# Second pass (batch norm, residual add, row layer norm): new order of the per-group stages on the Scalar and Vector engines

A Trainium2 kernel in raw Bass, reviewed for correctness before it was run.

## The reference

~~~python
import numpy as np
import jax
import jax.numpy as jnp
def _softmax(x, axis=-1):
    return jax.nn.softmax(x, axis=axis)
def _gelu(x):
    return jax.nn.gelu(x, approximate=True)
def _silu(x):
    return jax.nn.silu(x)
def _sigmoid(x):
    return jax.nn.sigmoid(x)
def _layernorm(x, axis=-1, eps=1e-05):
    m = jnp.mean(x, axis=axis, keepdims=True)
    v = jnp.var(x, axis=axis, keepdims=True)
    return (x - m) / jnp.sqrt(v + eps)
def _scatter_add(tgt, idx, src, axis=0):
    return tgt.at[idx].add(src)
def _segment_sum(src, seg, n):
    return jax.ops.segment_sum(src, seg, n)
kernel_name = 'mk_gnn_resnorm_d1_gnn_r32_ecaa13'
def setup_inputs(seed: int=0):
    np.random.seed(seed)
    _w = jnp.asarray
    def _rec_inputs():
        import jax
        import jax.numpy as jnp
        _gk = jax.random.key(seed)
        x = -7.329e-05 + 0.9999 * jax.random.normal(jax.random.fold_in(_gk, 1), (50000, 512), jnp.float32)
        _s = jax.random.randint(jax.random.fold_in(_gk, 2), (12500,), 0, 50000, jnp.int32)
        _d = jax.random.randint(jax.random.fold_in(_gk, 3), (12500,), 0, 50000, jnp.int32)
        _loop = jnp.arange(50000, dtype=jnp.int32)
        src = jnp.concatenate([_s, _d, _loop])
        dst = jnp.concatenate([_d, _s, _loop])
        _o = jnp.argsort(dst, stable=True)
        src = src[_o]
        dst = dst[_o]
        return (x, src, dst)
    x, src, dst = _rec_inputs()
    def _L0_gnn_setup():
        import jax, jax.numpy as jnp
        import numpy as np
        N = 3125
        E = 25000
        D_IN = 512
        D_OUT = 512
        EPS = 1e-05
        key = jax.random.key(seed)
        k = jax.random.split(key, 7)
        x = jax.random.normal(k[0], (N, D_IN), dtype=jnp.float32)
        edge_index = jax.random.randint(k[1], (2, E), 0, N, dtype=jnp.int64)
        W_l = jax.random.normal(k[2], (D_OUT, D_IN), dtype=jnp.float32) * 0.02
        b_l = jnp.zeros((D_OUT,), dtype=jnp.float32)
        W_r = jax.random.normal(k[3], (D_OUT, D_IN), dtype=jnp.float32) * 0.02
        gamma = jnp.ones((D_OUT,), dtype=jnp.float32)
        beta = jnp.zeros((D_OUT,), dtype=jnp.float32)
        return {'x': x, 'edge_index': edge_index, 'W_l': W_l, 'b_l': b_l, 'W_r': W_r, 'gamma': gamma, 'beta': beta}
    _L0_gnn_all = _L0_gnn_setup()
    _L0_gnn_in = {k: v for k, v in _L0_gnn_all.items() if k in ('W_l', 'b_l', 'W_r', 'gamma', 'beta')}
    del _L0_gnn_all
    return {'x': x, 'src': src, 'dst': dst, 'L0_gnn_W_l': _L0_gnn_in['W_l'], 'L0_gnn_b_l': _L0_gnn_in['b_l'], 'L0_gnn_W_r': _L0_gnn_in['W_r'], 'L0_gnn_gamma': _L0_gnn_in['gamma'], 'L0_gnn_beta': _L0_gnn_in['beta']}
def reference(x, src, dst, L0_gnn_W_l, L0_gnn_b_l, L0_gnn_W_r, L0_gnn_gamma, L0_gnn_beta):
    import jax
    import jax.numpy as jnp
    def _L0_gnn_ref(x, edge_index, W_l, b_l, W_r, gamma, beta):
        import jax, jax.numpy as jnp
        import numpy as np
        N = 3125
        E = 25000
        D_IN = 512
        D_OUT = 512
        EPS = 1e-05
        n = x.shape[0]
        src, dst = (edge_index[0], edge_index[1])
        summed = jax.ops.segment_sum(x[src], dst, num_segments=n)
        cnt = jax.ops.segment_sum(jnp.ones((src.shape[0],), x.dtype), dst, num_segments=n)
        aggr = summed / jnp.maximum(cnt, 1.0)[:, None]
        h = aggr @ W_l.T + b_l + x @ W_r.T
        mu = jnp.mean(h, axis=0)
        var = jnp.mean(jnp.square(h - mu), axis=0)
        h_norm = (h - mu) * jax.lax.rsqrt(var + EPS) * gamma + beta
        return jax.nn.relu(h_norm)
    edge_index = jnp.stack([src, dst])
    x = _layernorm(x + _L0_gnn_ref(x, edge_index, L0_gnn_W_l, L0_gnn_b_l, L0_gnn_W_r, L0_gnn_gamma, L0_gnn_beta), axis=-1)
    return x
_drawn_inputs = setup_inputs
def setup_inputs(seed=0):
    import zlib
    import numpy as np
    out = dict(_drawn_inputs(seed))
    spreads = {'L0_gnn_b_l': (0.0, 0.1), 'L0_gnn_gamma': (1.0, 0.2), 'L0_gnn_beta': (0.0, 0.1)}
    factors = {}
    for name, (base, spread) in spreads.items():
        noise = np.random.default_rng([zlib.crc32(name.encode()), seed]).standard_normal(out[name].shape)
        drawn = base * np.exp(spread * noise) if base else spread * noise
        out[name] = jnp.asarray(drawn.astype(out[name].dtype))
    for name, factor in factors.items():
        out[name] = (out[name] * factor).astype(out[name].dtype)
    return out
~~~

## The kernel before

This version passed the check below.

Parts that the change does not touch are left out, as marked.

~~~python
from contextlib import ExitStack
import concourse.bass as bass
from concourse import mybir
ALU = mybir.AluOpType
ACT = mybir.ActivationFunctionType
AX = mybir.AxisListType
F32 = mybir.dt.float32
F32R = mybir.dt.float32r
BF16 = mybir.dt.bfloat16
I32 = mybir.dt.int32
U32 = mybir.dt.uint32
P = 128
GT = 4
GR = GT * P
WIN = 3
LOOP = 2 * GT
H2 = 4
EPS = 1e-5
def largest_divisor(n, most):
    return max(k for k in range(1, most + 1) if n % k == 0)
def kernel_body(
    nc, x, src, dst, w_l, b_l, w_r, gamma, beta, out
):
    N, D = x.shape
    E = src.shape[0]
    KC = D // P
    TILES = -(-N // P)
    GROUPS = -(-TILES // GT)
    LAST_ROWS = N - (TILES - 1) * P
    EB = largest_divisor(E, P)
    NB = E // EB
    BP = largest_divisor(NB, P)
    BC = NB // BP
    PAIRS = (GROUPS - 1) // 2
    ROUNDS2 = (GROUPS - 1) // H2
    REST = LOOP * PAIRS
    EMPTY = 1 << 16
    assert D == KC * P and KC == GT and N < EMPTY and TILES <= 512
    assert WIN * EB >= P
    assert REST + 7 >= TILES and REST + LOOP >= GROUPS * GT - GT + 1 and PAIRS >= 1
    def rows_of(i):
        return LAST_ROWS if isinstance(i, int) and i == TILES - 1 else P
    def exists(i):
        return not isinstance(i, int) or 0 <= i < TILES
    CW = D + 8
    sum_dram = nc.dram_tensor("sum_scratch", (N, CW), F32).ap()
    mean_dram = nc.dram_tensor("mean_scratch", (N, D), F32).ap()
    h_dram = nc.dram_tensor("h_scratch", (GROUPS, P, KC, GR), F32).ap()
    def x_group(g):
        return x[bass.ds(g * GR, GR), :].rearrange("(t p) f -> p t f", p=P)
    with ExitStack() as ctx:
        def sem(name):
            return ctx.enter_context(nc.semaphore(name))
        def allocator(stack):
            return lambda name, shape, dt: stack.enter_context(nc.sbuf_tensor(name, shape, dt))
        sb = allocator(ctx)
        def ps(name, shape, dt=F32):
            return ctx.enter_context(nc.psum_tensor(name, shape, dt))
# ... lines 59 to 65 left out
        tri = sb("tri", [P, P], BF16)
        stats = sb("stats", [P, KC, GROUPS, 6], F32)
        vec = sb("vec", [P, 3, KC], F32)
        bn_mv = sb("bn_mv", [P, KC, 2], F32)
# ... lines 70 to 220 left out
        s_sd = sem("deviation_ready")
        s_rs = sem("inverse_ready")
        s_oa = sem("normalised_by_act")
        s_od = sem("normalised_by_dve")
# ... lines 225 to 227 left out
        def _(sp):
# ... lines 229 to 265 left out
            def load_x(g, b):
                if isinstance(g, int) and (g + 1) * GR > N:
# ... lines 268 to 271 left out
                    sp.dma_start(xs[0:LAST_ROWS, b, full], x[N - LAST_ROWS:N, :]).then_inc(s_xp, 16)
                else:
                    sp.dma_start(xs[:, b], x_group(g)).then_inc(s_x[b], 16)
            def group(g, b, after):
# ... lines 276 to 285 left out
            if PAIRS > 1:
                with sp.Fori(0, PAIRS - 1) as q:
                    for b in range(2):
                        group(2 * q + b, b, True)
            for g in range(2 * PAIRS - 2, GROUPS):
                group(g, g % 2, g + 2 < GROUPS)
            def load2(g, b):
                sp.dma_start(h2[:, b], h_dram[g]).then_inc(s_h2[b], 16)
                if isinstance(g, int) and (g + 1) * GR > N:
# ... lines 295 to 297 left out
                    sp.dma_start(x2[0:LAST_ROWS, b, full], x[N - LAST_ROWS:N, :]).then_inc(s_x2p, 16)
                else:
                    sp.dma_start(x2[:, b], x_group(g)).then_inc(s_x2[b], 16)
            def store2(g, b):
                if isinstance(g, int) and (g + 1) * GR > N:
# ... lines 303 to 307 left out
                    sp.dma_start(out[N - LAST_ROWS:N, :], o2[0:LAST_ROWS, b, full]).then_inc(s_os[b], 16)
                else:
                    sp.wait_ge(s_oa, 2 * g + 2)
                    sp.wait_ge(s_od, 2 * g + 2)
# ... lines 312 to 314 left out
            for g in range(H2):
                load2(g, g)
            rounds2 = (GROUPS - 1 - H2) // H2
            if rounds2 > 0:
                with sp.Fori(0, rounds2) as q:
                    for k in range(H2):
                        store2(H2 * q + k, k % 2)
                        load2(H2 * q + (k + H2), k)
            for g in range(H2 * max(rounds2, 0), GROUPS):
                store2(g, g % 2)
                if g + H2 < GROUPS:
                    load2(g + H2, g % H2)
            for b in range(2):
                stores = len(range(b, GROUPS, 2)) + (b == (GROUPS - 1) % 2)
                sp.wait_ge(s_os[b], 16 * stores)
        @block.tensor
        def _(pe):
# ... lines 332 to 346 left out
            for j in range(WIN):
                pe.wait_ge(s_p0, 2 + j)
                if j == 0:
                    pe.wait_ge(s_wl, 2 * KC)
                else:
                    pe.wait_ge(s_wu, j)
                for a in range(4):
# ... lines 354 to 374 left out
            def fill_slots(base, c):
                i = base + c
                b = c % 2
                pe.wait_ge(s_hot, i + 1)
                if not (isinstance(i, int) and i == 0):
                    pe.wait_ge(s_is, 4 * i - 3)
                for j in range(WIN):
# ... lines 382 to 387 left out
            def sum_rows(base, c):
# ... lines 389 to 391 left out
                pe.wait_ge(s_idx, i + 1)
                if not (isinstance(i, int) and i == 0):
                    pe.wait_ge(s_aggr, i)
                pe.matmul(pagg[:], spread[:, c % 4, :], rows_hi[:, b, :], start=True, stop=False)
                pe.matmul(pagg[:], spread[:, c % 4, :], rows_lo[:, b, :], start=False, stop=True).then_inc(s_agg, 1)
            def transpose_x(base, c):
# ... lines 398 to 400 left out
                if n < P:
                    pe.wait_ge(s_xp, 16)
                if not (isinstance(i, int) and i == 0):
                    pe.wait_ge(s_xl, i)
                for kc in range(KC):
                    last = pe.transpose(pxT[:, kc, 0:n], xs[0:n, b, t, kc * P:(kc + 1) * P], ident[0:n, 0:n])
                last.then_inc(s_xtr, 1)
            def transpose_aggr(base, c):
                i = base + c
                n = rows_of(i)
                pe.wait_ge(s_aggr, i + 1)
                if not (isinstance(i, int) and i == 0):
                    pe.wait_ge(s_al, i)
                for kc in range(KC):
                    last = pe.transpose(paT[:, kc, 0:n], aggr[0:n, c % 2, kc * P:(kc + 1) * P], ident[0:n, 0:n])
                last.then_inc(s_atr, 1)
            def product(base, c, m, hi, lo, first):
# ... lines 418 to 420 left out
                if isinstance(base, int):
                    cols = min(GR, N - (u // GT) * GR)
                for kc in range(KC):
                    for part, side in (("hi", hi), ("hi", lo), ("lo", hi)):
                        done = not first and kc == KC - 1 and part == "lo"
                        last = pe.matmul(ph[fc][:, 0:cols], wT[m, part][:, kc, fc * P:(fc + 1) * P],
                                         side[:, b, kc, 0:cols],
                                         start=first and kc == 0 and part == "hi" and side is hi, stop=done)
                return last
            def slot(base, c, main):
# ... lines 431 to 438 left out
                if isinstance(ready, int):
                    ready = min(ready, TILES)
                if main:
                    pe.wait_ge(s_hc, u + 1)
# ... lines 443 to 453 left out
            with pe.Fori(0, PAIRS) as q:
                for c in range(LOOP):
                    slot(LOOP * q, c, True)
            for c in range(GROUPS * GT - REST):
                slot(REST, c, True)
            def back(g, b, cols):
                for t in range(-(-cols // P)):
                    n = min(P, cols - t * P)
                    if t == 0:
                        pe.wait_ge(s_relu, GT * g + GT)
                    if not isinstance(g, int) or g > 0:
                        pe.wait_ge(s_y, GT * g + t - 3)
                    for fc in range(KC):
# ... lines 467 to 470 left out
            with pe.Fori(1, PAIRS) as q:
                for b in range(2):
                    back(2 * q + b, b, GR)
            for g in range(2 * PAIRS, GROUPS):
                back(g, g % 2, min(GR, N - g * GR))
        @block.scalar
        def _(act):
            for n in range(2 * KC):
                act.wait_ge(s_wT, n + 1)
                act.activation(wT["lr"[n // KC], "hi"][:, n % KC, :], ph[n % 4][:], ACT.Copy).then_inc(s_wh, 1)
            act.sem_inc(s_hc, 4)
            act.sem_inc(s_stfree, 2)
            act.wait_ge(s_tab, 1)
            act.wait_ge(s_vec, 48)
            def self_share(base, c):
                i = base + c
                b, t, n = c // GT % 2, c % GT, rows_of(i)
                act.wait_ge(s_x[b], 2 * base + 16 * (c // LOOP) + 16)
                if n < P:
                    act.wait_ge(s_xp, 16)
                act.wait_ge(s_is, 4 * i + 4)
                if not (isinstance(i, int) and i < 2):
                    act.wait_ge(s_aggr, i - 1)
                act.activation(x_self[0:n, c % 2, :], xs[0:n, b, t, :], ACT.Copy,
                               scale=ct[0:n, c % 4, 7:8]).then_inc(s_xself, 1)
            def hi_of(base, c, bank, ready, side, done):
                i = base + c
                b, t, n = c // GT % 2, c % GT, rows_of(i)
                act.wait_ge(ready, i + 1)
                if not (isinstance(i, int) and i < LOOP):
                    act.wait_ge(s_main, GT * (c // GT) + base - GT)
                act.activation(side[:, b, :, t * P:t * P + n], bank[:, :, 0:n], ACT.Copy).then_inc(done, 1)
            def rows_high(base, c):
                i = base + c
                if isinstance(i, int):
                    act.wait_ge(s_gat[c % 2], 16 * (i // 2 + 1))
                else:
                    act.wait_ge(s_gat[c % 2], 8 * base + 16 * (c // 2 + 1))
                if not (isinstance(i, int) and i < 2):
                    act.wait_ge(s_agg, i - 1)
                act.activation(rows_hi[:, c % 2, :], rows[:, c % 2, :], ACT.Copy).then_inc(s_gh, 1)
            def copy_h(base, c):
                u = base + c
                b, fc = c // GT % 2, c % GT
                cols = min(GR, N - (u // GT) * GR) if isinstance(base, int) else GR
                act.wait_ge(s_main, u + 1)
                if fc == 0:
                    g1 = c // GT + (base // GT if isinstance(base, int) else q2[0])
                    act.wait_ge(s_stfree, g1 + 1)
                    act.wait_ge(s_bn, GT * g1 + GT)
                act.activation(h_out[:, b, fc, 0:cols], ph[fc][:, 0:cols], ACT.Identity,
                               bias=vec[:, 0, fc:fc + 1]).then_inc(s_hc, 1)
            q2 = [0]
            def slot(base, c, main):
                if exists(base + c + 5):
                    self_share(base, c + 5)
                if exists(base + c + 4):
                    hi_of(base, c + 4, pxT, s_xtr, xT_hi, s_xh)
                    hi_of(base, c + 4, paT, s_atr, aT_hi, s_ah)
                if exists(base + c + 6):
                    rows_high(base, c + 6)
                if main:
                    copy_h(base, c)
            for c in range(-8, 0):
                slot(0, c, False)
            with act.Fori(0, PAIRS) as q:
                q2[0] = 2 * q
                for c in range(LOOP):
                    slot(LOOP * q, c, True)
            for c in range(GROUPS * GT - REST):
                slot(REST, c, True)
            act.wait_ge(s_bnv, 1)
            act.activation(bn_t[:, 0, :], bn_mv[:, :, 1], ACT.Sqrt, bias=eps_c[:]).then_inc(s_bns, 1)
            act.wait_ge(s_bnr, 1)
            def relu(g, k, loaded, cols):
                b = k % 2
                act.wait_ge(s_h2[k % H2], loaded)
                if not isinstance(g, int) or g >= 2:
                    act.wait_ge(s_t2, GT * g - GT)
                for fc in range(KC):
                    act.activation(r2[:, b, fc, 0:cols], h2[:, k % H2, fc, 0:cols], ACT.Relu,
                                   bias=bn_bias[:, fc:fc + 1], scale=bn_scale[:, fc:fc + 1]).then_inc(s_relu, 1)
            def root(g, k):
                b = k % 2
                act.wait_ge(s_m2, GT * g + GT)
                act.activation(sd2[:, b, :, 0], mv2[:, b, :, 1], ACT.Sqrt, bias=eps_c[:]).then_inc(s_sd, 1)
            def normalise(g, k):
                b = k % 2
                act.wait_ge(s_rs, 2 * g + 2)
                if not isinstance(g, int) or g >= 2:
                    act.wait_ge(s_os[b], 8 * (g - b))
                for t in range(2):
                    act.activation(o2[:, b, t, :], x2[:, k % H2, t, :], ACT.Identity, bias=nm2[:, b, t, :],
                                   scale=rs2[:, b, t, :]).then_inc(s_oa, 1)
            def step2(g, k, loaded):
                if not isinstance(g, int) or g < GROUPS:
                    relu(g, k, loaded, min(GR, N - g * GR) if isinstance(g, int) else GR)
                if not isinstance(g, int) or g > 0:
                    root(g - 1, k + 1)
                    normalise(g - 1, k - 1)
            for g in range(H2):
                step2(g, g, 16)
            if ROUNDS2 > 1:
                with act.Fori(1, ROUNDS2) as q:
                    for k in range(H2):
                        step2(H2 * q + k, k, 16 * q + 16)
            for g in range(H2 * max(ROUNDS2, 1), GROUPS + 1):
                step2(g, g, 16 * (g // H2) + 16)
        @block.vector
        def _(dve):
            steps = {s_pv: 0, s_gv: 0}
            def link(ins, s=s_pv):
                steps[s] += 1
                ins.then_inc(s, 1)
                dve.wait_ge(s, steps[s])
            dve.memset(eps_c[:], EPS)
            dve.memset(vals[:, :, :, 3:4], 1.0)
            dve.memset(ones_f[:], 1.0)
            dve.wait_ge(s_ends, 32)
            dve.wait_ge(s_const, 2)
            dve.tensor_copy(last_f[:], ends[:, 1, :, EB - 1])
            link(dve.tensor_scalar(part_i[:, 0], ends[:, 1], 1, None, ALU.add))
            link(dve.tensor_scalar(part_i[:, 2], part_i[:, 0], 8, None, ALU.logical_shift_right))
            link(dve.tensor_scalar(part_i[:, 3], part_i[:, 0], 255, None, ALU.bitwise_and))
            link(dve.tensor_scalar(part_i[:, 0], ends[:, 0], 8, None, ALU.logical_shift_right))
            link(dve.tensor_scalar(part_i[:, 1], ends[:, 0], 255, None, ALU.bitwise_and))
            link(dve.tensor_copy(part_b[:], part_i[:]))
            for c in range(BC):
                last = dve.tensor_scalar(before[:, c, :], d128[0:BP, :], last_f[:, c:c + 1], None, ALU.is_gt)
            last.then_inc(s_p0, 1)
            for n in range(2 * KC):
                dve.wait_ge(s_wh, n + 1)
                w = "lr"[n // KC]
                dve.tensor_tensor(wT[w, "lo"][:, n % KC, :], ph[n % 4][:], wT[w, "hi"][:, n % KC, :].bitcast(F32),
                                  ALU.subtract).then_inc(s_wl, 1)
            dve.wait_ge(s_first, 1)
            link(dve.tensor_copy(first_b[:], pslot[:, 0:TILES]))
            for j in range(WIN):
                for c in range(BC):
                    last = dve.tensor_scalar(pick[:, j, c, :], first_b[0:BP, :], block_id[0:BP, c, j:j + 1], None,
                                             ALU.is_equal)
                last.then_inc(s_p0, 1)
            a = slice(0, EB)
            for j in range(WIN):
                dve.wait_ge(s_win, j + 1)
                sh, slo, dh, dlo = (ph[k][a, 0:TILES] for k in range(4))
                dve.tensor_scalar(vals[a, j, 0:TILES, 0], sh, 256.0, None, ALU.subtract)
                dve.tensor_copy(vals[a, j, 0:TILES, 1], slo)
                dve.tensor_copy(tmp[a, 1], dlo)
                link(dve.tensor_scalar(tmp[a, 0], slo, 1.0, None, ALU.add))
                dve.scalar_tensor_tensor(tmp[a, 2], sh, 256.0, tmp[a, 0], ALU.mult, ALU.add)
                dve.scalar_tensor_tensor(tmp[a, 3], dh, 256.0, tmp[a, 1], ALU.mult, ALU.add).then_inc(s_wu, 1)
                dve.wait_ge(s_wu, j + 1)
                link(dve.tensor_tensor(tmp[a, 4], tmp[a, 2], tmp[a, 3], ALU.is_equal))
                dve.tensor_copy(vals[a, j, 0:TILES, 4], tmp[a, 4])
                link(dve.tensor_tensor(dl[a, j, 0:TILES], tmp[a, 3], d128_1[a, :], ALU.subtract))
                link(dve.tensor_scalar(tmp[a, 0], dl[a, j, 0:TILES], 0.0, None, ALU.is_ge))
                link(dve.scalar_tensor_tensor(in_tile[a, j, :], dl[a, j, 0:TILES], float(P), tmp[a, 0], ALU.is_lt, ALU.mult))
                dve.tensor_scalar(vals[a, j, 0:TILES, 2], dl[a, j, 0:TILES], float(P), None, ALU.subtract)
                last = dve.scalar_tensor_tensor(member[a, j, :], tmp[a, 4], 0.5, in_tile[a, j, :], ALU.is_lt, ALU.mult)
            last.then_inc(s_p0, 1)
            dve.wait_ge(s_rank, 1)
            for j in range(WIN):
                last = dve.scalar_tensor_tensor(slot1[a, j, 0:TILES], ph[j][a, 0:TILES], 1.0, member[a, j, :],
                                                ALU.add, ALU.mult)
            link(last)
            link(dve.tensor_reduce(covered[a, 0:1], in_tile[a], AX.XY, ALU.add))
            link(dve.tensor_scalar(in_tile[a], slot1[a, :, 0:TILES], float(P), None, ALU.is_gt))
            link(dve.tensor_reduce(covered[a, 1:2], in_tile[a], AX.XY, ALU.add))
            dve.tensor_tensor(covered[a, 0:1], covered[a, 0:1], covered[a, 1:2], ALU.subtract).then_inc(s_cov, 1)
            dve.wait_ge(s_covs, 1)
            link(dve.tensor_scalar(left_f[0:1, :], pslot[0:1, 0:1], -1.0, float(E), ALU.mult, ALU.add))
            dve.tensor_copy(left_over[0:1, :], left_f[0:1, :]).then_inc(s_flag, 1)
            dve.wait_ge(s_flag, 1)
            with dve.If(dve.value_load(left_over[0:1, 0:1], min_val=0, max_val=E) > 0):
                link(dve.memset(e_x[:], 1.0), s_gv)
                dve.memset(e_sum[:], 0.0).then_inc(s_zero, 1)
                with dve.Fori(0, NB) as n:
                    dve.wait_ge(s_sl, 48 * n + 48)
                    dve.tensor_copy(e_row_f[a, 0:EB], e_row[a, 0:EB])
                    dve.tensor_copy(e_dst_f[a], e_dst[a]).then_inc(s_eq, 1)
                    dve.wait_ge(s_eq, 3 * n + 1)
                    dve.tensor_scalar(same[a, 0:EB], e_row_f[a, 0:EB], e_dst_f[a], None, ALU.is_equal).then_inc(s_eq, 1)
                    dve.wait_ge(s_eq, 3 * n + 2)
                    dve.scalar_tensor_tensor(earlier[a, 0:EB], iota_0[a, 0:EB], part_no[a], same[a, 0:EB],
                                             ALU.is_lt, ALU.mult).then_inc(s_eq, 1)
                    dve.wait_ge(s_eq, 3 * n + 3)
                    dve.tensor_reduce(repeated[a], earlier[a, 0:EB], AX.X, ALU.max).then_inc(s_er, 1)
                    dve.wait_ge(s_er, n + 1)
                    dve.scalar_tensor_tensor(e_write[a], repeated[a], float(EMPTY), e_dst_f[a], ALU.mult, ALU.add)
                    dve.wait_ge(s_sp, n + 1)
                    dve.wait_ge(s_ss, 16 * n + 16)
                    dve.tensor_tensor(e_sum[a, 0:D], pagg[a, :], e_sum[a, 0:D], ALU.add)
                    dve.tensor_tensor(e_sum[a, D:CW], pslot[a, 0:CW - D], e_sum[a, D:CW], ALU.add).then_inc(s_sa, 1)
                def mean_tile(d, n):
                    dve.wait_ge(s_ml, 16 * d + 16)
                    dve.tensor_scalar(e_count[0:n], e_sum[0:n, D:D + 1], 1.0, None, ALU.max).then_inc(s_mc, 1)
                    dve.wait_ge(s_mc, 2 * d + 1)
                    dve.reciprocal(e_count[0:n], e_count[0:n]).then_inc(s_mc, 1)
                    dve.wait_ge(s_mc, 2 * d + 2)
                    dve.tensor_scalar(e_x[0:n, 0:D], e_sum[0:n, 0:D], e_count[0:n], None, ALU.mult).then_inc(s_mm, 1)
                with dve.Fori(0, TILES - 1) as d:
                    mean_tile(d, P)
# ... lines 674 to 689 left out
            def one_hots(base, c):
                i = base + c
                b = c % 2
                if not (isinstance(i, int) and i < 2):
                    dve.wait_ge(s_comp, i - 1)
                for j in range(WIN):
                    dve.tensor_scalar(hot_slot[a, b, j, :], iota_1[a, :], slot1[a, j, bass.ds(i, 1)], None, ALU.is_equal)
                for j in range(WIN):
                    last = dve.tensor_scalar(hot_dst[a, b, j, :], iota_0[a, :], dl[a, j, bass.ds(i, 1)], None, ALU.is_equal)
                last.then_inc(s_hot, 1)
            def indices(base, c):
                i = base + c
                k = c % 4
                dve.wait_ge(s_comp, i + 1)
                dve.tensor_copy(ct[:, k, 0:5], pslot[:, 0:5]).then_inc(s_is, 1)
                dve.wait_ge(s_is, 4 * i + 1)
                dve.scalar_tensor_tensor(ct[:, k, 5:6], ct[:, k, 0:1], 256.0, ct[:, k, 1:2], ALU.mult, ALU.add)
                dve.tensor_scalar(ct[:, k, 6:7], ct[:, k, 3:4], 1.0, None, ALU.max).then_inc(s_is, 1)
                dve.wait_ge(s_is, 4 * i + 2)
                dve.tensor_scalar(idx_u[:, k, :], ct[:, k, 5:6], float(EMPTY), None, ALU.add)
                dve.reciprocal(ct[:, k, 6:7], ct[:, k, 6:7]).then_inc(s_is, 1)
                dve.tensor_scalar(spread[:, k, :], iota_m[:], ct[:, k, 2:3], None, ALU.is_equal).then_inc(s_idx, 1)
                dve.wait_ge(s_is, 4 * i + 3)
                dve.tensor_tensor(ct[:, k, 7:8], ct[:, k, 4:5], ct[:, k, 6:7], ALU.mult).then_inc(s_is, 1)
            def mean(base, c):
                i = base + c
                n = rows_of(i)
                dve.wait_ge(s_agg, i + 1)
                dve.wait_ge(s_xself, i + 1)
                if not (isinstance(i, int) and i < 2):
                    dve.wait_ge(s_atr, i - 1)
                dve.scalar_tensor_tensor(aggr[0:n, c % 2, :], pagg[0:n, :], ct[0:n, c % 4, 6:7], x_self[0:n, c % 2, :],
                                         ALU.mult, ALU.add).then_inc(s_aggr, 1)
            def lo_of(base, c, bank, ready, hi, lo, done):
                i = base + c
                b, t, n = c // GT % 2, c % GT, rows_of(i)
                dve.wait_ge(ready, i + 1)
                dve.tensor_tensor(lo[:, b, :, t * P:t * P + n], bank[:, :, 0:n],
                                  hi[:, b, :, t * P:t * P + n].bitcast(F32), ALU.subtract).then_inc(done, 1)
            def count_h(base, c):
                u = base + c
                fc = c % GT
                cols = min(GR, N - (u // GT) * GR) if isinstance(base, int) else GR
                g = c // GT + (base // GT if isinstance(base, int) else q2[0])
                dve.wait_ge(s_hc, u + 5)
                dve.bn_stats(stats[:, fc, g, :], h_out[:, c // GT % 2, fc, 0:cols]).then_inc(s_bn, 1)
            q2 = [0]
            def slot(base, c, main):
                if exists(base + c + 7):
                    indices(base, c + 7)
                if exists(base + c + 5):
                    mean(base, c + 5)
                if exists(base + c + 8):
                    one_hots(base, c + 8)
                if exists(base + c + 4):
                    lo_of(base, c + 4, pxT, s_xh, xT_hi, xT_lo, s_xl)
                    lo_of(base, c + 4, paT, s_ah, aT_hi, aT_lo, s_al)
                if main:
                    count_h(base, c)
            for c in range(-8, 0):
                slot(0, c, False)
            with dve.Fori(0, PAIRS) as q:
                q2[0] = 2 * q
                for c in range(LOOP):
                    slot(LOOP * q, c, True)
            for c in range(GROUPS * GT - REST):
                slot(REST, c, True)
            dve.wait_ge(s_bn, GROUPS * GT + 8)
            dve.wait_ge(s_vec, 48)
            for fc in range(KC):
                last = dve.bn_aggr(bn_mv[:, fc, :], stats[:, fc].rearrange("p g s -> p (g s)"))
            last.then_inc(s_bnv, 1)
            dve.wait_ge(s_bns, 1)
            link(dve.reciprocal(bn_t[:, 1, :], bn_t[:, 0, :]))
            link(dve.tensor_tensor(bn_scale[:], bn_t[:, 1, :], vec[:, 1, :], ALU.mult))
            link(dve.tensor_tensor(bn_t[:, 2, :], bn_mv[:, :, 0], bn_scale[:], ALU.mult))
            dve.tensor_tensor(bn_bias[:], vec[:, 2, :], bn_t[:, 2, :], ALU.subtract).then_inc(s_bnr, 1)
            def sum_y(g, k, loaded, cols):
                b, tiles = k % 2, -(-cols // P)
                for t in range(tiles):
                    n = min(P, cols - t * P)
                    dve.wait_ge(s_t2, GT * g + t + 1)
                    if t == 0:
                        dve.wait_ge(s_x2[k % H2], loaded)
                    if n < P:
                        dve.wait_ge(s_x2p, 16)
                    dve.tensor_tensor(x2[0:n, k % H2, t, :], ph[t][0:n, :], x2[0:n, k % H2, t, :],
                                      ALU.add).then_inc(s_y, 1)
                if not isinstance(g, int) or g >= 2:
                    dve.wait_ge(s_oa, 2 * g - 2)
                for t in range(tiles):
                    n = min(P, cols - t * P)
                    dve.wait_ge(s_y, GT * g + t + 1)
                    dve.bn_stats(st2[0:n, b, t, :], x2[0:n, k % H2, t, :]).then_inc(s_m1, 1)
                dve.wait_ge(s_m1, GT * g + tiles)
                dve.sem_inc(s_all, 1)
                for t in range(tiles):
                    n = min(P, cols - t * P)
                    last = dve.bn_aggr(mv2[0:n, b, t, :], st2[0:n, b, t, :])
                    last.then_inc(s_m2, 1 if t < tiles - 1 else GT - tiles + 1)
            def step2(g, k, loaded):
                if not isinstance(g, int) or g < GROUPS:
                    sum_y(g, k, loaded, min(GR, N - g * GR) if isinstance(g, int) else GR)
                if not isinstance(g, int) or g > 0:
                    normalise(g - 1, k - 1)
            def normalise(g, k):
                b = k % 2
                dve.wait_ge(s_sd, g + 1)
                dve.reciprocal(rs2[:, b], sd2[:, b]).then_inc(s_rs, 1)
                dve.wait_ge(s_rs, 2 * g + 1)
                dve.scalar_tensor_tensor(nm2[:, b, :, 0], mv2[:, b, :, 0], -1.0, rs2[:, b, :, 0],
                                         ALU.mult, ALU.mult).then_inc(s_rs, 1)
                if not isinstance(g, int) or g >= 2:
                    dve.wait_ge(s_os[b], 8 * (g - b))
                for t in range(2, GT):
                    n = min(P, N - g * GR - t * P) if isinstance(g, int) else P
                    if n > 0:
                        dve.tensor_scalar(o2[0:n, b, t, :], x2[0:n, k % H2, t, :], mv2[0:n, b, t, 0:1],
                                          rs2[0:n, b, t, :], ALU.subtract, ALU.mult).then_inc(s_od, 1)
            dve.memset(mv2[:], 1.0).then_inc(s_mz, 1)
            dve.wait_ge(s_mz, 1)
            for g in range(H2):
                step2(g, g, 16)
            if ROUNDS2 > 1:
                with dve.Fori(1, ROUNDS2) as q:
                    for k in range(H2):
                        step2(H2 * q + k, k, 16 * q + 16)
            for g in range(H2 * max(ROUNDS2, 1), GROUPS + 1):
                step2(g, g, 16 * (g // H2) + 16)
        @block.gpsimd
        def _(pool):
            def number(t, pattern, base, channel):
                return pool.iota(t, pattern, base=base, channel_multiplier=channel, allow_small_or_imprecise_dtypes=True)
            pool.memset(ident[:], 0.0)
            pool.memset(tri[:], 1.0)
            pool.memset(ones_b[:], 1.0).then_inc(s_pool0, 1)
            pool.wait_ge(s_pool0, 1)
            pool.affine_select(out=ident[:], in_=ident[:], compare_op=ALU.not_equal, fill=1.0, base=0,
                               pattern=[[-1, P]], channel_multiplier=1).then_inc(s_const, 1)
            pool.affine_select(out=tri[:], in_=tri[:], compare_op=ALU.is_gt, fill=0.0, base=0,
                               pattern=[[1, P]], channel_multiplier=-1)
            number(d128[:], [[P, TILES]], 0, 0)
            number(d128_1[:], [[P, TILES]], 1, 0)
            number(block_id[:], [[BP, BC], [-1, WIN]], 0, 1)
            number(row_i[:, 0], [[EB, WIN], [P, TILES]], 0, 1)
            number(part_no[:], [[0, 1]], 0, 1)
            number(iota_m[:], [[1, P]], -P, 0)
            number(iota_0[:], [[1, P]], 0, 0)
            number(iota_1[:], [[1, P]], 1, 0).then_inc(s_const, 1)
            pool.wait_ge(s_flag, 1)
            left = pool.value_load(left_over[0:1, 0:1], min_val=0, max_val=E)
            def indexed(out, table, of, index, scatter=False):
                by = bass.IndirectOffsetOnAxis(ap=index, axis=0)
                return pool.indirect_dma_start(out=table if scatter else out, out_offset=by if scatter else None,
                                               in_=out if scatter else table, in_offset=None if scatter else by,
                                               bounds_check=of - 1, oob_is_err=False)
            with pool.If(left > 0):
                pool.wait_ge(s_zf, 16 * TILES)
                with pool.Fori(0, NB) as n:
                    pool.wait_ge(s_sl, 48 * n + 48)
                    pool.sem_inc(s_go, 1)
                    indexed(e_x[0:EB, 0:D], x[:, :], N, e_src[0:EB, :]).then_inc(s_sg, 16)
                    indexed(e_sum[0:EB, :], sum_dram[:, :], N, e_dst[0:EB, :]).then_inc(s_ss, 16)
                    pool.wait_ge(s_sa, n + 1)
                    pool.sem_inc(s_go, 1)
                    indexed(e_sum[0:EB, :], sum_dram[:, :], N, e_write[0:EB, :], scatter=True).then_inc(s_sc, 16)
                    pool.wait_ge(s_sc, 16 * n + 16)
                    pool.sem_inc(s_blk, 1)
            pool.wait_ge(s_tab, 1)
            pool.memset(rows[:], 0.0).then_inc(s_pool0, 1)
            pool.wait_ge(s_pool0, 2)
            last_row = pool.alloc_register("last_row")
            pool.reg_mov(last_row, N - 1)
            def gather(base, c):
                i = base + c
                pool.wait_ge(s_idx, i + 1)
                if not (isinstance(i, int) and i < 2):
                    pool.wait_ge(s_gl, i - 1)
                pool.sem_inc(s_go, 1)
                with pool.If(left > 0):
                    indexed(rows[:, c % 2, :], mean_dram[:, :], N, idx_u[:, c % 4, :]).then_inc(s_gat[c % 2], 16)
                with pool.Else():
                    indexed(rows[:, c % 2, :], x[:, :], N, idx_u[:, c % 4, :]).then_inc(s_gat[c % 2], 16)
            def rows_low(base, c):
                i = base + c
                pool.wait_ge(s_gh, i + 1)
                pool.tensor_tensor(rows_lo[:, c % 2, :], rows[:, c % 2, :], rows_hi[:, c % 2, :].bitcast(F32),
                                   ALU.subtract).then_inc(s_gl, 1)
            def slot(base, c):
                if exists(base + c + 7):
                    gather(base, c + 7)
                if exists(base + c + 6):
                    rows_low(base, c + 6)
            for c in range(-8, 0):
                slot(0, c)
            with pool.Fori(0, PAIRS) as q:
                for c in range(LOOP):
                    slot(LOOP * q, c)
            for c in range(TILES - REST):
                slot(REST, c)
_INS = ["x", "src", "dst", "L0_gnn_W_l", "L0_gnn_b_l", "L0_gnn_W_r", "L0_gnn_gamma", "L0_gnn_beta"]
def kernel(**inputs):
    import numpy as np
    import concourse.bacc as bacc
    from concourse.bass_utils import run_bass_kernel_spmd
    nc = bacc.Bacc("TRN2", target_bir_lowering=False, num_devices=1)
    arrays, args = {}, []
    for name in _INS:
        a = np.ascontiguousarray(inputs[name])
        arrays[name] = a
        args.append(nc.dram_tensor(name, a.shape, mybir.dt.from_np(a.dtype), kind="ExternalInput").ap())
    out = nc.dram_tensor("out", arrays["x"].shape, F32, kind="ExternalOutput").ap()
    kernel_body(nc, *args, out)
    return run_bass_kernel_spmd(nc, [arrays], core_ids=[0]).results[0]["out"]
~~~

## The change

The second pass handles 98 groups of 512 rows. For each it applies the batch norm with ReLU, transposes back, adds `x` and layer-normalises the rows. The change pipelines these stages more deeply: ACT issues `relu(g + 1)` first, then `normalise(g - 1)`, then `root(g)`. DVE splits its old `normalise` into `invert` (reciprocal and negated mean) and the final scaling, and runs `sum_y(g)`, `normalise(g - 1)`, `invert(g)`. The final scaling of one group thus fills the time in which the next group's statistics pass between the two engines.

~~~diff
--- before.py
+++ after.py
@@ -562,21 +562,23 @@
                 for t in range(2):
                     act.activation(o2[:, b, t, :], x2[:, k % H2, t, :], ACT.Identity, bias=nm2[:, b, t, :],
                                    scale=rs2[:, b, t, :]).then_inc(s_oa, 1)
             def step2(g, k, loaded):
+                if not isinstance(g, int) or g + 1 < GROUPS:
+                    relu(g + 1, k + 1, loaded, min(GR, N - (g + 1) * GR) if isinstance(g, int) else GR)
+                if not isinstance(g, int) or g > 0:
+                    normalise(g - 1, k - 1)
                 if not isinstance(g, int) or g < GROUPS:
-                    relu(g, k, loaded, min(GR, N - g * GR) if isinstance(g, int) else GR)
-                if not isinstance(g, int) or g > 0:
-                    root(g - 1, k + 1)
-                    normalise(g - 1, k - 1)
+                    root(g, k)
+            relu(0, 0, 16, GR)
             for g in range(H2):
-                step2(g, g, 16)
+                step2(g, g, 16 * ((g + 1) // H2) + 16)
             if ROUNDS2 > 1:
                 with act.Fori(1, ROUNDS2) as q:
                     for k in range(H2):
-                        step2(H2 * q + k, k, 16 * q + 16)
+                        step2(H2 * q + k, k, 16 * q + 16 * ((k + 1) // H2) + 16)
             for g in range(H2 * max(ROUNDS2, 1), GROUPS + 1):
-                step2(g, g, 16 * (g // H2) + 16)
+                step2(g, g, 16 * ((g + 1) // H2) + 16)
         @block.vector
         def _(dve):
             steps = {s_pv: 0, s_gv: 0}
             def link(ins, s=s_pv):
@@ -786,27 +788,32 @@
                 for t in range(tiles):
                     n = min(P, cols - t * P)
                     last = dve.bn_aggr(mv2[0:n, b, t, :], st2[0:n, b, t, :])
                     last.then_inc(s_m2, 1 if t < tiles - 1 else GT - tiles + 1)
-            def step2(g, k, loaded):
-                if not isinstance(g, int) or g < GROUPS:
-                    sum_y(g, k, loaded, min(GR, N - g * GR) if isinstance(g, int) else GR)
-                if not isinstance(g, int) or g > 0:
-                    normalise(g - 1, k - 1)
-            def normalise(g, k):
+            def invert(g, k):
                 b = k % 2
                 dve.wait_ge(s_sd, g + 1)
                 dve.reciprocal(rs2[:, b], sd2[:, b]).then_inc(s_rs, 1)
                 dve.wait_ge(s_rs, 2 * g + 1)
                 dve.scalar_tensor_tensor(nm2[:, b, :, 0], mv2[:, b, :, 0], -1.0, rs2[:, b, :, 0],
                                          ALU.mult, ALU.mult).then_inc(s_rs, 1)
+            def normalise(g, k):
+                b = k % 2
+                dve.wait_ge(s_rs, 2 * g + 2)
                 if not isinstance(g, int) or g >= 2:
                     dve.wait_ge(s_os[b], 8 * (g - b))
                 for t in range(2, GT):
                     n = min(P, N - g * GR - t * P) if isinstance(g, int) else P
                     if n > 0:
                         dve.tensor_scalar(o2[0:n, b, t, :], x2[0:n, k % H2, t, :], mv2[0:n, b, t, 0:1],
                                           rs2[0:n, b, t, :], ALU.subtract, ALU.mult).then_inc(s_od, 1)
+            def step2(g, k, loaded):
+                if not isinstance(g, int) or g < GROUPS:
+                    sum_y(g, k, loaded, min(GR, N - g * GR) if isinstance(g, int) else GR)
+                if not isinstance(g, int) or g > 0:
+                    normalise(g - 1, k - 1)
+                if not isinstance(g, int) or g < GROUPS:
+                    invert(g, k)
             dve.memset(mv2[:], 1.0).then_inc(s_mz, 1)
             dve.wait_ge(s_mz, 1)
             for g in range(H2):
                 step2(g, g, 16)
~~~

## The check

The check is the build for the chip, then a run in the instruction-level simulator with its race detector on. The run must end, and the outputs must be finite and agree with the reference within bounds. The ways it can end:

A. it passes
B. a data race: two accesses to the same memory (SBUF, PSUM or DRAM) that nothing orders, a PSUM bank conflict among them
C. a semaphore race: a wait that different increments can meet, or an increment or clear that is not ordered with a wait and can change what the wait sees
D. deadlock or hang: instructions wait on each other for ever, whether the build finds the cycle, the simulator stops, or the run times out
E. NaN or inf turns up in an output or on the way
F. wrong values: finite, but they differ from the reference by more than the check allows
G. a read of memory that was never written or still holds another tile's data, or an access out of bounds
H. the build refuses the kernel: no space, an operand or instruction that the hardware rules do not allow, or a check of the builder such as low-precision accumulation
I. the chip stops the program with an error

## The review, before the run

Numbers: N = 50000, TILES = 391, GROUPS = 98, ROUNDS2 = 24. Group 97 has 336 columns, which is three tiles, the last of 80 rows.

**Trip counts.** ACT issues `relu(0)`, then `step2` for g = 0..3, 4..95 in the loop, and 96..98.
- `relu(g + 1)` covers 1..97, `root(g)` covers 0..97, and `normalise(g - 1)` covers 0..97.
- The loop's last ReLU is group 96, a full one, so the fixed `GR` is right. Group 97 is reached with integer g = 96 and gets 336 columns.
- DVE's `invert` covers 0..97 and its `normalise` covers 0..97.

**Load waits.** ReLU of group m needs `s_h2[m % 4]` at 16·(m//4)+16.
- g = 3 gives 32 for slot 0.
- Loop k = 3, q = 23 gives 400, which is group 96, the 25th load of slot 0.
- g = 96 gives 400 for slot 1, which is group 97.
- A slot's next load follows `store2` of the group it held, so two loads cannot satisfy one wait.

**r2.** `relu(g+1)` waits `s_t2 >= GT*(g+1) - GT` = 4g. Every transpose of group g−1, the last reader of that half, is then done.

**rs2 and nm2 (least trusted).** `invert(g)` now runs one step earlier and overwrites the half that ACT's `normalise(g-2)` reads. `sum_y(g)`, ahead of it on DVE, holds `dve.wait_ge(s_oa, 2 * g - 2)`, which is exactly the completion of `normalise(g-2)`. DVE's own `normalise(g-2)` is a step earlier in its queue, and the wait `dve.wait_ge(s_m1, GT * g + tiles)` in `sum_y(g)`, on later DVE instructions, covers it.

**sd2.** `root(g)` overwrites what `invert(g-2)` read. ACT has already waited `s_rs >= 2(g-2)+2` in `normalise(g-2)`, one step earlier.

**mv2.** `bn_aggr(g)` overwrites the half read by `root(g-2)`. The same `s_oa` wait covers it, because `root(g-2)` precedes `normalise(g-2)` on ACT. DVE's readers of that half come earlier in its queue, and the `s_m1` wait ahead of `bn_aggr(g)`, on later DVE instructions, covers them.

**Reads after writes.** `invert(g)` reads mv2 behind `s_sd >= g+1`, which follows `s_m2 >= 4g+4`. The separated `normalise` has its own `dve.wait_ge(s_rs, 2 * g + 2)`, so rs2 is complete. ACT waits for the same value before using nm2.

**x2, h2, o2.** `load2(g+4)` follows `store2(g)`, which waits on `s_oa` and `s_od`. The o2 writers still wait `s_os[b] >= 8*(g-b)`, the stores up to g−2.

**PSUM.** PE writes `ph[t]` behind `s_y >= GT*g+t-3`, the previous group's read of that bank. This is unchanged.

**Deadlock.**
- At ACT step g, `relu(g+1)` needs transposes of g−1 and the load behind `store2(g-3)`. That store needs both normalisations of g−3, issued at step g−2.
- `normalise(g-1)` needs `invert(g-1)`, which needs `root(g-1)` from ACT step g−1.
- `root(g)` needs `sum_y(g)`. That needs `relu(g)` from ACT step g−1 and `normalise(g-2)`, also from step g−1.
- `invert(g)` needs `root(g)`, which waits on nothing later from DVE. Each edge points backward, so there is no cycle.
- Start: `relu(0)`, `relu(1)` and `root(0)` run without needing any normalisation.

**Last group.** `s_m2` gains 1+1+2 = 4, reaching 392 as waited. The unused entries of mv2 hold finite group-95 values, as before. `s_od` gains one increment, as before.

**Parity.** k+1 = 4 maps to slot 0, half 0; k−1 = −1 maps to slot 3, half 1. Both match the group's own numbering.

**Semaphore races.** `s_rs`, `s_sd` and `s_oa` each have one producing engine and rise in order.

**Build and numerics.** Shapes, dtypes and arithmetic are unchanged. The register-valued waits have forms already present, and `invert` and `normalise` are defined before use. Relu, Identity and Sqrt were already interleaved here.

The remaining doubt lies in the omitted SBUF layout. `invert(0)` first writes rs2 and nm2 earlier than before, but only after `s_x2[0]`, `s_t2` and `s_sd` have been waited.

Chances: A 91%, B 3%, C 1%, D 2%, E 0.5%, F 1%, G 0.5%, H 0.5%, I 0.5%.
Forecast: A.

## The result

The version passed the check.

## Which parts matter

Each of these was run through the same check:

- the change without its part at lines 566 to 572 (from `if not isinstance(g, int) or g < GROUPS:`) of the kernel before: deadlocked ("DeadlockException: Deadlock detected! / simulate(): machine quiescent with 6 timeline(s) still parked — deadlock: /   core 0 I-1777: parked on SemWait { wait: SyncWait { sync_type: semaphore, id: 176, ant_name: Some("relu_ready"), wait_mode: sem_ge_reg, wait_value: None, wait_reg: Some("PE_tmp_1773") }, receive_overhead_ns: 12 }")
- the change without its part at lines 576 to 578 (from `step2(H2 * q + k, k, 16 * q + 16)`) of the kernel before: failed with a data race ("RaceCondition: Single-core race (core 0) / READ(h2) without proper synchronization with prior op WRITE(h2) that updates h2_loaded0 to 48, but this READ only waited on h2_loaded0 >= 32. The prior op is SDMA packets on HWDGE queue of SP (qSPDynamicHW) engines 0,1,2,3,4,5,6,7,8,9,10,11,12,13,14,15 (#225 on engine 0). / Prior Instruction I-270 :  SP DMACopy out=[dt.float32@h2_set:[[8192, 128], [1, 2048]], R64[SP_bcreg0_lo:SP_bcreg0_hi]] in=[dt.float32@h_scratch_set:R[SP_tmp_268][[2048, 128], [1, 2048]], R64[SP_bcreg0_lo:SP_bcreg0_hi]] queue=qSPDynamicHW mode")

## Why

**Pass.** The whole version built, ended, raised no race and agreed with the reference. The two runs with a part left out both break on one thing: the pairing of the ReLU that a step issues with the load count it waits for.

**h2 load counts.** `step2(g, k, loaded)` on ACT now issues `relu(g + 1, k + 1, ...)`, whose `act.wait_ge(s_h2[k % H2], loaded)` is for slot (k+1) % 4. At k = 3 the slot wraps to 0 and the load is one round later. The loop's `16 * q + 16 * ((k + 1) // H2) + 16` therefore adds 16 at that k only.

*Old loop counts under the new body: data race.* Slot 0 receives groups 0, 4 and 8, which raise its count to 16, 32 and 48. At q = 1, k = 3 the step issues `relu(8)`, and the old `16 * q + 16` gives 32, the count of group 4. The tool names exactly this: the write "updates h2_loaded0 to 48, but this READ only waited on h2_loaded0 >= 32". The tail line restored with it changes nothing, since the only ReLU there, group 97, waits for 400 under either formula.

*Old body and prologue under the new loop counts: deadlock.* On ACT, `relu(7)` at q = 1, k = 3 comes first, then `root(6)` and `normalise(6)`, then `normalise(7)` in the next step. On SP, `store2(6)` comes before `store2(7)`, which comes before `load2(11)`. The step passes 48 to `relu(7)`, but slot 3 reaches 48 only with its third load, group 11. So ACT's `relu(7)` waits for `load2(11)`. SP stands before it at `store2(6)`, whose `sp.wait_ge(s_oa, 2 * g + 2)` needs 14, and ACT supplies that only behind `relu(7)`. The one printed waiter is parked on "relu_ready" with a register threshold, which fits PE's `back` for group 7. The rest is counted from the code; the message gives neither trip nor value.

This deadlock does not show that the old stage order on ACT is wrong beside the new DVE order. Counted by hand, the load count alone closes the cycle. Old order with old counts beside the new DVE code: not run.

**rs2 and nm2.** `invert(g)` overwrites the half that ACT's `normalise(g-2)` reads. `sum_y(g)` stands before it and holds `dve.wait_ge(s_oa, 2 * g - 2)`, the count after `normalise(g-2)`. In addition `dve.wait_ge(s_sd, g + 1)` waits for `root(g)`, which follows `normalise(g-2)` on ACT. Placing `invert(g)` ahead of `sum_y(g)` would deadlock by this reading, since `root(g)` needs the statistics from `sum_y(g)`. Not run.

**mv2 and sd2.** `bn_aggr(g)` is behind the same `s_oa` wait, and `root(g-2)` precedes `normalise(g-2)` on ACT. `root(g)` overwrites sd2 only after `act.wait_ge(s_rs, 2 * g + 2)` in `normalise(g-2)`, where the `g` of the wait is that call's own argument. Slips here: not run.

**r2.** The wait inside `relu` uses its own argument, so for g+1 it asks `s_t2` for 4g, all transposes through group g−1. Leaving it at the step's g would ask for one group too few. By reading, `root(g-1)`, one step earlier on ACT, has already waited through `s_m2` for `sum_y(g-1)`, which itself waits for those transposes. Not run.

**Not settled.** No run leaves out any DVE part, so whether the check needs the split into `invert` and `normalise` is not shown. DVE's new `dve.wait_ge(s_rs, 2 * g + 2)` also looks stronger than its data need: that stage reads rs2 but not nm2, and `invert` has already waited for `2 * g + 1`. No run removes it.

## On a chip

The check takes no times, so whether the new stage order is faster on a chip is open; nothing shown settles it. The Trainium skill page "ScalarE: Activation LUTs" says that `Sqrt` is a table approximation with a loose error budget; `root` uses it as before the change.

## The review in hindsight

The review forecast A and was right. The deciding step was under "Load waits": it took the ReLU actually issued, group m = g+1, and checked its slot's count, with "g = 3 gives 32 for slot 0" and "Loop k = 3, q = 23 gives 400". Both left-out runs fail on that arithmetic. The deadlock paragraph also had the kind of edge that matters, a load behind a store (there `store2(g-3)`).

Its ranking was not tested. It marked rs2 and nm2 as least trusted, and no run touches them; both runs show the h2 thresholds as a fragile place: 16 too few is a race and 16 too many is a deadlock. It tested the prologue's last step and the loop's final trip, but never said that the new order and the new counts stand or fall together.

One reason was right but named a wait stronger than needed. It credits DVE's own `dve.wait_ge(s_rs, 2 * g + 2)` with making rs2 complete, yet `invert` already holds DVE at `2 * g + 1`, which covers the reciprocal.

## What to carry to other kernels

When a stage is moved one step earlier in a software pipeline, recompute every semaphore threshold it receives from the index it now works on, above all at the trip where the slot number wraps. Count both ways: in the runs above one load too few was a data race and one load too many was a deadlock, because the awaited load stood behind a store that needed the waiter's own later work. Change the stage order and its counts as one unit, since each half alone failed here.
